# A change to a kernel

A Trainium2 kernel in Tile. Each change is traced through the code before it is run; then its result is given, and at the end why.

## The inputs

From the reference program:

~~~python
kernel_name = 'mk_conv_seq_d2_conv_nchw96_9faea7'
~~~

The reference program's inputs, by name, type and shape:

~~~text
x: float32 [32, 96, 56, 56]
L0_conv_w1: float32 [576, 96, 1, 1]
L0_conv_g1: float32 [576]
L0_conv_b1: float32 [576]
L0_conv_m1: float32 [576]
L0_conv_v1: float32 [576]
L0_conv_w2: float32 [576, 1, 3, 3]
L0_conv_g2: float32 [576]
L0_conv_b2: float32 [576]
L0_conv_m2: float32 [576]
L0_conv_v2: float32 [576]
L0_conv_se_w1: float32 [24, 576, 1, 1]
L0_conv_se_b1: float32 [24]
L0_conv_se_w2: float32 [576, 24, 1, 1]
L0_conv_se_b2: float32 [576]
L0_conv_w3: float32 [96, 576, 1, 1]
L0_conv_g3: float32 [96]
L0_conv_b3: float32 [96]
L0_conv_m3: float32 [96]
L0_conv_v3: float32 [96]
L1_conv_fdh_w: float32 [96, 1, 7, 1]
L1_conv_fdh_b: float32 [96]
L1_conv_fdw_w: float32 [96, 1, 1, 7]
L1_conv_fdw_b: float32 [96]
L1_conv_cp1_w: float32 [24, 288, 1, 1]
L1_conv_cp1_b: float32 [24]
L1_conv_cp2_w: float32 [96, 24, 1, 1]
L1_conv_cp2_b: float32 [96]
L1_conv_sdh_w: float32 [3, 1, 15, 1]
L1_conv_sdh_b: float32 [3]
L1_conv_sdw_w: float32 [3, 1, 1, 15]
L1_conv_sdw_b: float32 [3]
L1_conv_sr1_w: float32 [3, 1, 3, 3]
L1_conv_sr1_b: float32 [3]
L1_conv_sr2_w: float32 [1, 3, 1, 1]
L1_conv_sr2_b: float32 [1]
L1_conv_off_w: float32 [18, 101, 3, 3]
L1_conv_off_b: float32 [18]
L1_conv_dg1_w: float32 [50, 101, 3, 3]
L1_conv_dg1_b: float32 [50]
L1_conv_dg2_w: float32 [1, 50, 1, 1]
L1_conv_dg2_b: float32 [1]
L1_conv_base_w: float32 [96, 96, 3, 3]
L1_conv_base_b: float32 [96]
L1_conv_def_w: float32 [96, 96, 3, 3]
L1_conv_def_b: float32 [96]
L1_conv_bn_g: float32 [96]
L1_conv_bn_b: float32 [96]
~~~

## The kernel

This version passes the check below. Parts that the changes do not touch are left out, as marked.

~~~python
from contextlib import ExitStack
import concourse.bass as bass
import concourse.tile as tile
from concourse import mybir, bass_isa
from concourse._compat import with_exitstack
FP = mybir.dt.float32
I32 = mybir.dt.int32
AF = mybir.ActivationFunctionType
ALU = mybir.AluOpType
AX = mybir.AxisListType
PSUM = bass.MemoryType.PSUM
DRAM = bass.MemoryType.DRAM
MAGIC = 12582912.0
C, H, W = 96, 56, 56
HW = H * W
HID, RED = 576, 24
NCH = 5
RB = 8
NB = H // RB
NBW = RB * W
HP, WP = H + 2, W + 2
V = W // 2 + 1
UB = H // NB
CA = C + 5
CJ = CA + 3
NOFF, NTAP = 18, 9
TPE = 3, 1, 5
PD = 2
HY, WY = H + 2 * PD, W + 2 * PD
ER = 7
EW = ER * W
NBD = H // RB
BW = NBW
TS = 4
NTX = W // TS
NTH = NTX // 2
TP = TS * TS
GROUPS = ((0, 3),), ((3, 5), (5, 7))
REACH = PD
SB = TS + 2 * REACH
NS = SB * SB
KP = NTAP * TP
BC = 64
QC = 32
KA = 7
DMID = CA // 2
OFF0 = 64
MAUX = OFF0 + NOFF
MID = C // 4
PT = 2 * W
TQ = RB // 2
GP = 112
GT = BW // GP
NP = C // 2
NPB = 16
NE = 6
CG = 8
NG = C // 2 // CG
KG = 3
AHEAD = 1
READY = 1
KS = 15
TAB = HP * WP
EPS = 1e-5
HH = H // 2
HB = HH * W
SPREAD = 0.45
UNITS = [(c, 0) for c in range(4)] + [(4, None)] + [(c, 1) for c in range(4)]
def fake_quant(nc, pool, w, parts, tag):
    flat = w if len(w.shape) == 2 else w.rearrange("p a b -> p (a b)")
    n = flat.shape[1]
    mx = pool.tile([parts, 1], FP, name=f"mx_{tag}")
    nc.vector.tensor_reduce(mx, flat, AX.X, ALU.max, apply_absolute_value=True)
    top = pool.tile([parts, 1], FP, name=f"top_{tag}")
    nc.gpsimd.partition_all_reduce(top, mx, parts, bass_isa.ReduceOp.absmax)
    r127 = 1.0 / 127.0
    q0 = pool.tile([parts, 1], FP, name=f"q0_{tag}")
    nc.vector.tensor_scalar(q0, top, r127, None, ALU.mult)
    rest = pool.tile([parts, 1], FP, name=f"rest_{tag}")
    nc.vector.scalar_tensor_tensor(rest, q0, -128.0, top, ALU.mult, ALU.add)
    nc.vector.tensor_tensor(rest, rest, q0, ALU.add)
    scale = pool.tile([parts, 1], FP, name=f"scale_{tag}")
    nc.vector.scalar_tensor_tensor(scale, rest, r127, q0, ALU.mult, ALU.add)
    inv = pool.tile([parts, 1], FP, name=f"inv_{tag}")
    nc.vector.reciprocal(inv, scale)
    q = pool.tile([parts, n], FP, name=f"q_{tag}")
# ... lines 87 to 90 left out
def bn_affine(nc, pool, g, b, m, v, tag):
    shape = list(g.shape)
    std = pool.tile(shape, FP, name=f"std_{tag}")
    nc.vector.tensor_scalar(std, v, EPS, None, ALU.add)
    nc.scalar.activation(std, std, AF.Sqrt)
    nc.vector.reciprocal(std, std)
    inv = pool.tile(shape, FP, name=f"bninv_{tag}")
    nc.vector.tensor_tensor(inv, g, std, ALU.mult)
    sh = pool.tile(shape, FP, name=f"bnsh_{tag}")
    nc.vector.tensor_tensor(sh, m, inv, ALU.mult)
    nc.vector.tensor_tensor(sh, b, sh, ALU.subtract)
    return inv, sh
def bank(p):
    return p["mm"].tile([128, 512], FP, name="mm")
def hidden_constants(tc, ctx, a, p):
    nc = tc.nc
    cp = ctx.enter_context(tc.tile_pool(name="l0c", bufs=1))
    w = p["w0"] = {}
    for name, shape in (("w1", [C, HID]), ("w2", [128, NCH, 9]), ("w3", [128, NCH, C])):
        w[name] = cp.tile(shape, FP, name=name)
        nc.sync.dma_start(w[name], a[name + "L"])
    for name in ("sew1", "seb1", "sew2", "seb2"):
        w[name] = cp.tile(list(a[name].shape), FP, name=name)
        nc.scalar.dma_start(w[name], a[name])
    for name, parts in (("w1", C), ("w2", 128), ("w3", 128)):
        with tc.tile_pool(name=f"fq{name}", bufs=1) as tp:
            fake_quant(nc, tp, w[name], parts, name)
    with tc.tile_pool(name="l0v", bufs=1) as tp:
        vec = tp.tile([128, 8, NCH], FP, name="vec")
        nc.scalar.dma_start(vec, a["hidvec"])
        vec3 = tp.tile([C, 4], FP, name="vec3")
        nc.scalar.dma_start(vec3, a["bn3"])
        for n, v in ((1, vec[:, :4]), (2, vec[:, 4:]), (3, vec3.unsqueeze(2))):
            inv, sh = bn_affine(nc, tp, v[:, 0], v[:, 1], v[:, 2], v[:, 3], n)
            for key, t in ((f"inv{n}", inv), (f"sh{n}", sh)):
                w[key] = cp.tile(list(t.shape), FP, name=key)
                nc.vector.tensor_copy(w[key], t)
    p["hp"] = [cp.tile([128, HH + 2, WP], FP, name=f"hp{i}") for i in range(2)]
# ... lines 129 to 131 left out
def expand(nc, p, xts, unit):
    w = p["w0"]
    ch, half = unit
# ... lines 135 to 138 left out
    w1 = w["w1"][:, ch * 128 : min(HID, ch * 128 + 128)]
    def piece(parts, row0, rows):
        pt = bank(p)
        for p0, hf in parts:
            r0 = row0 - 1 + hf
            nc.tensor.matmul(pt[p0 : p0 + w1.shape[1], : rows * W], w1, xts[hf][:, r0 * W : (r0 + rows) * W],
                             start=True, stop=True)
        lo = parts[0][0]
        hi = parts[-1][0] + w1.shape[1]
        nc.scalar.activation(h1[lo:hi, row0 : row0 + rows, 1 : 1 + W],
                             pt[lo:hi, : rows * W].rearrange("p (h w) -> p h w", h=rows), AF.Silu,
                             bias=sh[lo:hi], scale=inv[lo:hi])
# ... lines 151 to 161 left out
        for rows in (ER + 1, ER, ER, ER):
# ... lines 163 to 165 left out
def diagonals(nc, p):
    v = p["vp"].tile([128, NTAP, NTH, 2, TP], FP, name="v")
    v = v.rearrange("p k t s n -> p (k t s n)")[:, : NCH * len(TPE) * 128].rearrange("p (c k m) -> p c k m", c=NCH, m=128)
    for ch in range(NCH):
        for i, k in enumerate(TPE):
            nc.scalar.mul(v[:, ch, i], p["w"]["ident"], p["w0"]["w2"][:, ch, k : k + 1])
    return v
def hidden(tc, p, x, xn, h2d, pooled, defer):
    nc = tc.nc
    w = p["w0"]
    def rows_of(x, half):
        xt = p["xt"].tile([C, (HH + 1) * W], FP, name="xt")
        r0 = half * (HH - 1)
        nc.sync.dma_start(xt, x[:, r0 : r0 + HH + 1].rearrange("c h w -> c (h w)"))
        return xt
    xts = p.pop("xts", None) or [rows_of(x, 0), rows_of(x, 1)]
    for _ in expand(nc, p, xts, UNITS[0]):
        yield
    def finish(u, acc):
        ch = UNITS[u][0]
        flat = acc.rearrange("p h w -> p (h w)")
        nc.scalar.activation(flat, flat, AF.Silu, bias=w["sh2"][:, ch : ch + 1], scale=w["inv2"][:, ch : ch + 1],
                             accum_out=pooled[:, u : u + 1])
        nc.scalar.dma_start(h2d[u], flat)
    before = None
    for u, (ch, half) in enumerate(UNITS):
        h1 = p["h1"]
        more = expand(nc, p, xts, UNITS[u + 1]) if u + 1 < len(UNITS) else iter(())
        if xn is not None and u in (5, 8):
            p.setdefault("xts", []).append(rows_of(xn, int(u == 8)))
        acc = p["acch"].tile([128, HH, W], FP, name="acch")
        rows_of_tap = lambda dy: (int(half == 0 and dy == 0), HH - int(half == 1 and dy == 2))
        diag = p.get("diag")
        taps = [k for k in (4, 0, 1, 2, 3, 5, 6, 7, 8) if diag is None or k not in TPE]
        parts = []
        if diag is not None:
            for r0 in range(0, HH, ER):
                pt = bank(p)[:, :EW].rearrange("p (h w) -> p h w", h=ER)
                for i, k in enumerate(TPE):
                    dy, dx = divmod(k, 3)
                    lo, hi = rows_of_tap(dy)
                    lo, hi = max(r0, lo), min(r0 + ER, hi)
                    nc.tensor.matmul(pt[:, lo - r0 : hi - r0], diag[:, ch, i], h1[:, dy + lo : dy + hi, dx : dx + W],
                                     start=(i == 0), stop=(i == len(TPE) - 1))
                parts.append((slice(r0, r0 + ER), pt))
            next(more, None)
            yield
        for n, k in enumerate(taps):
            dy, dx = divmod(k, 3)
            lo, hi = rows_of_tap(dy)
            win = h1[:, dy + lo : dy + hi, dx : dx + W]
            wk = w["w2"][:, ch, k : k + 1]
            if n == 0:
                for rs, pt in parts:
                    nc.vector.scalar_tensor_tensor(acc[:, rs], win[:, rs], wk, pt, ALU.mult, ALU.add)
                if not parts:
                    nc.vector.tensor_scalar(acc, win, wk, None, ALU.mult)
            else:
                nc.vector.scalar_tensor_tensor(acc[:, lo:hi], win, wk, acc[:, lo:hi], ALU.mult, ALU.add)
            if n % 2:
# ... lines 226 to 229 left out
        for _ in more:
            pass
        before = acc
    defer(lambda: finish(len(UNITS) - 1, before))
def sigmoid(nc, out, src, bias):
    nc.scalar.activation(out, src, AF.Tanh, bias=bias, scale=0.5)
    nc.vector.tensor_scalar(out, out, 0.5, 0.5, ALU.mult, ALU.add)
def squeeze(nc, p, pooled):
    w = p["w0"]
    p1 = p["acc"].tile([128, 512], FP, name="acc")
    for u, (ch, _) in enumerate(UNITS):
        nc.tensor.matmul(p1[:RED, 0:1], w["sew1"][:, ch], pooled[:, u : u + 1],
                         start=(u == 0), stop=(u == len(UNITS) - 1))
    s1 = p["sp"].tile([RED, 1], FP, name="s1")
    nc.scalar.activation(s1, p1[:RED, 0:1], AF.Silu, bias=w["seb1"], scale=1.0 / HW)
    yield
    for ch in range(NCH):
        nc.tensor.matmul(p1[:, 8 + ch : 9 + ch], w["sew2"][:, ch], s1, start=True, stop=True)
    s2 = p["sp"].tile([128, NCH], FP, name="s2")
    nc.vector.tensor_tensor(s2, p1[:, 8 : 8 + NCH], w["seb2"], ALU.add)
    nc.scalar.activation(s2, s2, AF.Tanh, scale=0.5)
    nc.vector.tensor_scalar(s2, s2, 0.5, 0.5, ALU.mult, ALU.add)
    w3s = p["w3s"].tile([128, NCH, C], FP, name="w3s")
    nc.vector.tensor_tensor(w3s, w["w3"], s2.unsqueeze(2).to_broadcast([128, NCH, C]), ALU.mult)
    p["w3scaled"] = w3s
    yield
def project_loads(nc, p, x, h2d, q):
    half, n0 = divmod(q * EW, HB)
    terms = [(u, ch, slice(0, 128)) for u, (ch, hf) in enumerate(UNITS) if hf == half]
    terms.append((4, 4, slice(64 * half, 64 * half + 64)))
    rows = []
    for u, ch, ps in terms:
        hq = p["hq"].tile([128, EW], FP, name="hq")
        nc.sync.dma_start(hq[ps], h2d[u, ps, n0 : n0 + EW])
        rows.append((ch, ps, hq))
    return rows
def residual_load(nc, p, x, q):
    xr = p["xc"].tile([C, EW], FP, name="xc")
    nc.gpsimd.dma_start(xr, x[:, q * ER : (q + 1) * ER].rearrange("c h w -> c (h w)"))
    return xr
def project(nc, p, rows):
    w, w3s = p["w0"], p["w3scaled"]
    pt = bank(p)
    for i, (ch, ps, hq) in enumerate(rows):
        nc.tensor.matmul(pt[:C, :EW], w3s[ps, ch], hq[ps], start=(i == 0), stop=(i == NCH - 1))
    o = p["o"].tile([C, EW], FP, name="o")
    nc.scalar.activation(o, pt[:C, :EW], AF.Identity, bias=w["sh3"], scale=w["inv3"])
    return o
def dft_mag(nc, p, src, gate=None):
    w = p["w"]
    hwc = src.rearrange("c (h w) -> h c w", h=H)
    s1 = p["s1p"].tile([2 * W, NP, 2 * V], FP, name="s1")
    if gate is None:
        parts = p["sq"].tile([2 * W, 2, NPB * V], FP, name="sq")[:, :, : NG * W].rearrange("p k (g w) -> p k g w", g=NG)
    x2s = []
    def load(g):
        if g < NG:
            x2 = p["x2"].tile([2 * H, CG, W], FP, name="x2")
            for half in range(2):
                c0 = half * C // 2 + g * CG
                nc.sync.dma_start(x2[half * H : (half + 1) * H], hwc[:, c0 : c0 + CG])
            x2s.append(x2)
    def weigh(g):
        if gate is not None and g < NG:
            nc.gpsimd.tensor_tensor(x2s[g], x2s[g], gate.unsqueeze(1).to_broadcast([2 * H, CG, W]), ALU.mult)
    def sums(g):
        sq = bank(p)[: 2 * H, : CG * W].rearrange("h (c w) -> h c w", c=CG)
        nc.scalar.activation(sq, x2s[g], AF.Square)
        for k, t in enumerate((x2s[g], sq)):
            nc.vector.tensor_reduce(parts[:, k, g], t.rearrange("h c w -> h w c"), AX.X, ALU.add)
    for g in range(3):
        load(g)
    for _ in range(2):
        yield
    weigh(0)
    weigh(1)
    yield
    if gate is not None:
        yield
    for g in range(NG):
        pt = bank(p)
        for i in range(CG // 2):
            nc.tensor.matmul(pt[: 2 * W, i * 4 * V : (i + 1) * 4 * V],
                             x2s[g][:, 2 * i : 2 * i + 2, :].rearrange("h c w -> h (c w)"), w["FU"],
                             start=True, stop=True)
        if gate is None:
            sums(g)
        weigh(g + 2)
        load(g + 3)
        nc.scalar.copy(s1.rearrange("p (h q) u -> p h q u", h=2)[:, :, g * CG // 2 : (g + 1) * CG // 2],
                       pt[: 2 * W, : 2 * CG * V].rearrange("p (q h u) -> p h q u", h=2, u=2 * V))
        yield
    if gate is None:
        p["sums"] = p["sp"].tile([2 * H, 2, W], FP, name="sums")
        nc.vector.tensor_reduce(p["sums"], parts.rearrange("p k g w -> p k w g"), AX.X, ALU.add)
    mag = s1[:, :, :V]
    for j in range(0, NP, NPB):
        n = NPB * V
        sq = p["sq"].tile([2 * W, 2, n], FP, name="sq")
        cos, sin = s1[:, j : j + NPB, :V], s1[:, j : j + NPB, V:]
        for part, first, second in ((0, (0, cos), (1, sin)), (1, (0, sin), (2, cos))):
            pt = bank(p)
            for k, (g, m) in enumerate((first, second)):
                nc.tensor.matmul(pt[: 2 * W, :n].rearrange("p (q u) -> p q u", q=NPB), w["GV"][:, g], m,
                                 start=(k == 0), stop=(k == 1))
            nc.scalar.activation(sq[:, part], pt[: 2 * W, :n], AF.Square)
        nc.vector.tensor_tensor(mag[:, j : j + NPB], sq[:, 0].rearrange("p (q u) -> p q u", q=NPB),
                                sq[:, 1].rearrange("p (q u) -> p q u", q=NPB), ALU.add)
        yield
    nc.scalar.activation(mag, mag, AF.Sqrt)
    p["magnitude"] = mag
def resized_spectrum(nc, p, mag, name, scale=None):
    m2 = p["sp"].tile([2 * W, V], FP, name=f"m_{name}")
    if scale is not None:
        nc.vector.tensor_tensor(mag, mag, scale.unsqueeze(2).to_broadcast([2 * W, NP, V]), ALU.mult)
    nc.vector.tensor_reduce(m2, mag.rearrange("p q u -> p u q"), AX.X, ALU.add)
    yield
    pf = p["acc"].tile([128, 512], FP, name="acc")
    nc.tensor.matmul(pf[:V, : 2 * W], m2, p["w"]["RT2"], start=True, stop=True)
    rs = p["sp"].tile([V, 2, W], FP, name=name)
    nc.scalar.copy(rs.rearrange("p m w -> p (m w)"), pf[:V, : 2 * W])
    p["resized"] = rs
    yield
def attend(tc, p, b, x, h2d, pooled, x1, given=False):
    nc = tc.nc
    w = p["w"]
    if not given:
        rows = [project_loads(nc, p, x, h2d, 0)]
        yield from squeeze(nc, p, pooled)
        rows.append(project_loads(nc, p, x, h2d, 1))
        for _ in range(2):
            yield
        for q in range(H // ER):
            xr = residual_load(nc, p, x, q)
            o = project(nc, p, rows.pop(0))
            yield
            if q + 2 < H // ER:
                rows.append(project_loads(nc, p, x, h2d, q + 2))
            nc.gpsimd.tensor_tensor(o, o, xr, ALU.add)
            nc.gpsimd.dma_start(x1[:, q * EW : (q + 1) * EW], o)
            yield
    yield
    yield from dft_mag(nc, p, x1)
    mag = p["magnitude"]
    s3 = p["sp"].tile([H, 2, W], FP, name="s3")
    pm = p["acc"].tile([128, 512], FP, name="acc")
    nc.tensor.matmul(pm[:H, : 2 * W], w["fold"], p["sums"].rearrange("p k w -> p (k w)"), start=True, stop=True)
    nc.scalar.activation(s3[:, 1], pm[:H, W : 2 * W], AF.Sqrt, bias=w["eps6"][:H], scale=1.0 / C)
    nc.scalar.mul(s3[:, 0], pm[:H, :W], 1.0 / C)
    yield
    yield from resized_spectrum(nc, p, mag, "fe")
    fe = p["resized"]
    mas = p["sp"].tile([2 * W, 2, NP], FP, name="mas")
    edge = p["sp"].tile([2 * W, NP, NE], FP, name="edge")
    nc.vector.tensor_copy(edge[:, :, :4], mag[:, :, :4])
    nc.vector.tensor_copy(edge[:, :, 4:5], mag[:, :, V - 1 : V])
    nc.vector.tensor_reduce(edge[:, :, 5:], mag, AX.X, ALU.add)
    for m in range(2):
        we = p["sp"].tile([2 * W, NP, NE], FP, name="we")
        nc.vector.tensor_tensor(we, edge, w["wa"][:, m], ALU.mult)
        nc.vector.tensor_reduce(mas[:, m], we, AX.X, ALU.add)
    qs = p["sp"].tile([2 * W, 2, 3, NP], FP, name="qs")
    for m in range(2):
        nc.vector.tensor_tensor(qs[:, m], mas[:, m].unsqueeze(1).to_broadcast([2 * W, 3, NP]), w["wb"][:, m], ALU.mult)
    nc.vector.tensor_tensor(qs[:, 0], qs[:, 0], qs[:, 1], ALU.add)
    yield
    pc = p["acc"].tile([128, 512], FP, name="acc")
    for k in range(3):
        nc.tensor.matmul(pc[:NP, 8 + 2 * k : 10 + 2 * k], qs[:, 0, k], w["two"], start=True, stop=True)
    g = p["sp"].tile([NP, 3, 2], FP, name="g")
    nc.scalar.copy(g.rearrange("p k c -> p (k c)"), pc[:NP, 8:14])
    yield
    for n in range(6):
        k, c = divmod(n, 2)
        nc.tensor.matmul(pc[: 2 * MID, 0:1], w["cp1"][:, k, c], g[:, k, c : c + 1], start=(n == 0), stop=(n == 5))
    c1 = p["sp"].tile([2 * MID, 1], FP, name="c1")
    nc.scalar.activation(c1, pc[: 2 * MID, 0:1], AF.Relu, bias=w["cp1b"])
    yield
    nc.tensor.matmul(pc[:C, 1:2], w["cp2"], c1[:MID], start=True, stop=True)
    c2 = p["sp"].tile([2 * MID, 2 * W], FP, name="c2")
    nc.vector.tensor_scalar(c2, w["twoT"], c1, None, ALU.mult)
    ca = p["ca"].tile([C, 1], FP, name="ca")
    sigmoid(nc, ca, pc[:C, 1:2], w["half"]("cp2_b", C))
    p["ca", b] = ca
    yield
    nc.tensor.matmul(pc[: 2 * W, 64 : 64 + NP], c2, w["cp2X"], start=True, stop=True)
    cx = p["sp"].tile([2 * W, NP], FP, name="cx")
    nc.vector.tensor_tensor(cx, pc[: 2 * W, 64 : 64 + NP], w["cp2bX"], ALU.add)
    nc.scalar.activation(cx, cx, AF.Tanh, scale=0.5)
    nc.vector.tensor_scalar(cx, cx, 0.5, 0.5, ALU.mult, ALU.add)
    p1 = p["acc"].tile([128, 512], FP, name="acc")
    t1 = p["sp"].tile([W, 3, H], FP, name="t1")
    for m in range(3):
        t = p1[:W, m * H : (m + 1) * H]
        if m < 2:
            nc.tensor.matmul(t, s3[:, m], w["thT"][:, m], start=True, stop=True)
        else:
            nc.tensor.matmul(t, fe[:, 0], w["thT"][:V, 2], start=True, stop=False)
            nc.tensor.matmul(t, fe[:, 1], w["thM"], start=False, stop=True)
        nc.scalar.activation(t1[:, m], t, AF.Identity, bias=w["sdh_b"](m, W))
    yield
    p2 = p["acc"].tile([128, 512], FP, name="acc")
    s4 = p["s4"][b % 2]
    for m in range(3):
        nc.tensor.matmul(p2[:H, m * W : (m + 1) * W], t1[:, m], w["twT"][:, m], start=True, stop=True)
        nc.scalar.activation(s4[:, m, 1 : 1 + W], p2[:H, m * W : (m + 1) * W], AF.Identity, bias=w["sdw_b"](m, H))
    yield
    p3 = p["acc"].tile([128, 512], FP, name="acc")
    r = p["sp"].tile([H, 3, W], FP, name="r")
    for m in range(3):
        for dx in range(3):
            nc.tensor.matmul(p3[:H, m * W : (m + 1) * W], w["tv"][:, m, dx], s4[:, m, dx : dx + W],
                             start=(dx == 0), stop=(dx == 2))
        nc.scalar.activation(r[:, m], p3[:H, m * W : (m + 1) * W], AF.Relu, bias=w["sr1_b"](m, H))
    sa = p["sp"].tile([H, W], FP, name="sa")
    nc.vector.tensor_scalar(sa, r[:, 0], w["sr2_w"](0, H), None, ALU.mult)
    for m in (1, 2):
        nc.vector.scalar_tensor_tensor(sa, r[:, m], w["sr2_w"](m, H), sa, ALU.mult, ALU.add)
    p4 = p["acc"].tile([128, 512], FP, name="acc")
    nc.tensor.matmul(p4[: 2 * H, :W], w["dup"], sa, start=True, stop=True)
    sa = p["sp"].tile([2 * H, W], FP, name="sa2")
    sigmoid(nc, sa, p4[: 2 * H, :W], w["half"]("sr2_b", 2 * H))
    yield
    sad = p["dp"].tile([1, HW], FP, name="sad")
    nc.gpsimd.dma_start(sad.rearrange("o (h w) -> (o h) w", h=H), sa[:H])
    p["sa", b] = sad
    yield
    yield from dft_mag(nc, p, x1, sa)
    yield
    yield from resized_spectrum(nc, p, p["magnitude"], "fy", cx)
    fy = p["resized"]
    pz = p["acc"].tile([128, 512], FP, name="acc")
    for m in range(2):
        nc.tensor.matmul(pz[:H, H : H + W], w["rows2"][:, m], fy[:, m], start=(m == 0), stop=(m == 1))
    fq = p["sp"].tile([H, W], FP, name="fq")
    nc.scalar.copy(fq, pz[:H, H : H + W])
    yield
    fqd = p["dp"].tile([1, H, W], FP, name="fqd")
    nc.gpsimd.dma_start(fqd.rearrange("o h w -> (o h) w"), fq)
    p["fq", b] = fqd
def load_rows(nc, p, yp, b, x1, r0, r1):
    rows = yp[:C, PD + r0 : PD + r1, PD : PD + W]
    nc.sync.dma_start(rows, x1.rearrange("c (h w) -> c h w", h=H)[:, r0:r1])
    sab = p["q2"].tile([C, RB, W], FP, name="sab")[:, : r1 - r0]
    nc.gpsimd.dma_start(sab, p["sa", b].rearrange("o (h w) -> o h w", h=H)[:, r0:r1].to_broadcast([C, r1 - r0, W]))
    return rows, sab
def attend_rows(nc, p, b, rows, sab):
    nc.vector.scalar_tensor_tensor(rows, rows, p["ca", b], sab, ALU.mult, ALU.mult)
def load_freq(nc, p, yp, b, r0, r1):
    nc.sync.dma_start(yp[CA - 1 : CA, PD + r0 : PD + r1, PD : PD + W], p["fq", b][:, r0:r1])
def conv3(nc, out, weights, yp, channels, j):
    view = out.rearrange("p (h w) -> p h w", h=RB)
    for k in range(NTAP):
        dy, dx = divmod(k, 3)
        r0 = j * RB + dy + PD - 1
        nc.tensor.matmul(view, weights[:, k], yp[:channels, r0 : r0 + RB, dx + PD - 1 : dx + PD - 1 + W],
                         start=(k == 0), stop=(k == NTAP - 1))
def aux_conv(nc, p, yp, j):
    w = p["w"]
    pa = bank(p)
    conv3(nc, pa[:MAUX, :BW], w["aux"], yp, CA, j)
    hid = p["hid"].tile([DMID, BW], FP, name="hid")
    nc.scalar.activation(hid, pa[:DMID, :BW], AF.Relu, bias=w["dg1b"])
    return hid, pa[OFF0 : OFF0 + NOFF, :BW]
def joint_conv(nc, p, yp, j):
    w = p["w"]
    pa = bank(p)
    conv3(nc, pa[:, :BW], w["joint"], yp, CJ, j)
    hid = p["hid"].tile([DMID, BW], FP, name="hid")
    nc.scalar.activation(hid, pa[:DMID, :BW], AF.Relu, bias=w["dg1b"])
    yb = p["yb"].tile([C, BW], FP, name="yb")
# ... lines 501 to 503 left out
    for k in range(NTAP):
        dy, dx = divmod(k, 3)
        r0 = j * RB + dy + PD - 1
        nc.tensor.matmul(pb[k % 2 * BC : (k % 2 + 1) * BC, :BW].rearrange("p (h w) -> p h w", h=RB), w["base"][:, k],
                         yp[:C, r0 : r0 + RB, dx + PD - 1 : dx + PD - 1 + W], start=(k < 2), stop=(k > NTAP - 3))
    yield
    nc.scalar.activation(yb[:BC], pb[:BC, :BW], AF.Identity, bias=w["cv"]("base_b")[:BC])
    yield
    nc.vector.tensor_tensor(yb[:BC], yb[:BC], pb[BC:, :BW], ALU.add)
def offsets(nc, p, yp, j, top, hids, ybs, hds):
    w = p["w"]
    joint = joint_conv(nc, p, yp, j)
    hid, yb, pa = next(joint)
    hids.append(hid)
    ybs.append(yb)
    at = p["off"].tile([NOFF, NTX, 2, TP], FP, name="at")
    for s in range(2):
# ... lines 521 to 523 left out
    od = p["dp"].tile([NTX, 2, NOFF, TP], FP, name="od")
# ... lines 525 to 530 left out
    next(joint, None)
    nc.vector.tensor_reduce(top, at.rearrange("o t s p -> o (t s p)"), AX.X, ALU.max, apply_absolute_value=True)
    for _ in range(4):
        yield
    ht = p["ht"].tile([SB * NTX, 4, KP], FP, name="ht")
    src = od.rearrange("t s o p -> t (s o p)").unsqueeze(0).to_broadcast([SB, NTX, 4 * KP])
    nc.sync.dma_start(ht.rearrange("q n k -> q (n k)"), src)
    for _ in range(6):
        yield
# ... lines 540 to 542 left out
    hd = p["dp"].tile([4, SB, NTX, KP], FP, name="hd")
    nc.scalar.dma_start(hd.rearrange("x i t n -> (i t) x n"), ht)
    hds.append(hd)
def weights_load(nc, p, hd, h):
    src = hd.rearrange("n i t k -> n i (t k)")[:, :, h * NTH * KP : (h + 1) * NTH * KP]
    wc = p["wc"].tile([2 * NS, NTH * KP], FP, name="wc")
    wr = p["wr"].tile([2 * NS, NTH * KP], FP, name="wr")
    for s in range(2):
        ps = slice(s * NS, (s + 1) * NS)
        nc.sync.dma_start(wc[ps], src[2 * s].unsqueeze(0).to_broadcast([SB, SB, NTH * KP]))
        nc.sync.dma_start(wr[ps], src[2 * s + 1].unsqueeze(1).to_broadcast([SB, SB, NTH * KP]))
    return wc, wr
def weights(nc, wc, wr):
    nc.vector.tensor_tensor(wc, wc, wr, ALU.mult)
    return wc
def block_channels(nc, p, yp, j, h):
    yt = p["yt"].tile([2 * NS, NTH, C], FP, name="yt")
    yb = p["ybl"].tile([C, NTH, 2, SB, SB], FP, name="ybl")
    src = yp[:C, j * RB : j * RB + SB, h * NTH * TS : h * NTH * TS + SB]
# ... lines 562 to 565 left out
        pt = bank(p)
# ... lines 567 to 571 left out
def sample_tiles(nc, p, yt, s, v, group):
    pts = [(bank(p), bank(p)) for _ in group]
    for (lo, hi), pt in zip(group, pts):
        for t in range(lo, hi):
            for k in range(2):
                ps = slice(k * NS, (k + 1) * NS)
                nc.tensor.matmul(pt[k][:C, (t - lo) * KP : (t - lo + 1) * KP], yt[ps, t], s[ps, t * KP : (t + 1) * KP],
                                 start=True, stop=True)
    for (lo, hi), pt in zip(group, pts):
        for k in range(2):
            nc.scalar.copy(v[:C, :, lo:hi, k].rearrange("c k t p -> c t k p"),
                           pt[k][:C, : (hi - lo) * KP].rearrange("c (t k p) -> c t k p", t=hi - lo, k=NTAP))
def pack(nc, v):
    for i in range(3):
        nc.scalar.copy(v[C:, 1 + 2 * i : 3 + 2 * i], v[i * QC : (i + 1) * QC, KA:])
def deform(nc, p, pd, v, h):
    out = pd[:C, :BW].rearrange("c (q w) -> c q w", q=RB)[:, :, h * W // 2 : (h + 1) * W // 2]
    for k in range(KA):
        ks = slice(0, 128 if k else C)
        nc.tensor.matmul(out.rearrange("c q (t x) -> c t q x", x=TS), p["w"]["def"][ks, k],
                         v[ks, k].rearrange("c t s (r x) -> c t (s r) x", r=TS),
                         start=(k == 0), stop=(k == KA - 1))
def gate_of(nc, p, hid):
    pg = bank(p)
    nc.tensor.matmul(pg[:C, :BW], p["w"]["dg2"], hid, start=True, stop=True)
    gate = p["q1"].tile([C, BW], FP, name="gate")
    nc.scalar.activation(gate, pg[:C, :BW], AF.Tanh, bias=p["w"]["half"]("dg2_b", C), scale=0.5)
    return gate
def base_conv(nc, p, j, yp):
    pb = bank(p)
    conv3(nc, pb[:C, :BW], p["w"]["base"], yp, C, j)
    yb = p["q1"].tile([C, BW], FP, name="yb")
    nc.scalar.activation(yb, pb[:C, :BW], AF.Identity, bias=p["w"]["cv"]("base_b"))
    return yb
def combine(nc, p, j, pd, yb, gate, st):
    z = p["q2"].tile([C, BW], FP, name="z")
    nc.vector.scalar_tensor_tensor(z, pd[:C, :BW], p["w"]["cv"]("def_b"), yb, ALU.add, ALU.subtract)
    nc.vector.scalar_tensor_tensor(z, gate, 1.0, z, ALU.add, ALU.mult)
    nc.vector.scalar_tensor_tensor(z, z, 0.5, yb, ALU.mult, ALU.add)
    nc.vector.bn_stats(st[:, j], z)
    return z
def constants(tc, ctx, a, p, gather=False):
    nc = tc.nc
    cp = ctx.enter_context(tc.tile_pool(name="l1c", bufs=1))
    w = p["w"] = {}
    p["cp"] = cp
    def load(name, key=None, bcast=None):
        src = a[name]
        shape = list(src.shape)
        if bcast:
            shape[0] = bcast
            src = src.to_broadcast(shape)
        t = cp.tile(shape, FP, name=f"c_{name}")
        nc.scalar.dma_start(t, src)
        w[key or name] = t
        return t
# ... lines 628 to 655 left out
    hv = cp.tile([2 * H, 3], FP, name="halves")
# ... lines 657 to 661 left out
    w["dg2"] = cp.tile([DMID, C], FP, name="dg2r")
    nc.vector.tensor_copy(w["dg2"], dg2.to_broadcast([DMID, C]))
    w["one"] = cp.tile([NTX * SB, 1], FP, name="one")
    nc.gpsimd.memset(w["one"], 1.0)
    w["eps6"] = cp.tile([128, 1], FP, name="eps6")
    nc.gpsimd.memset(w["eps6"], 1e-6)
    wa = cp.tile([2 * W, 2, NP, NE], FP, name="wa")
    wb = cp.tile([2 * W, 2, 3, NP], FP, name="wb")
    gb = cp.tile([C, 3], FP, name="gbias")
    with tc.tile_pool(name="l1w", bufs=1) as wp:
        def temp(name, bcast=None):
            src = a[name]
            shape = [bcast or src.shape[0]] + list(src.shape[1:])
            t = wp.tile(shape, FP, name=f"t_{name}")
            nc.scalar.dma_start(t, src.to_broadcast(shape) if bcast else src)
            return t
        ap, bp, fdh, fdw = temp("apad", 2 * W), temp("bpad"), temp("fdhX"), temp("fdwX")
        ta = wp.tile([2 * W, NP, NE], FP, name="ta")
        tb = wp.tile([2 * W, 3, NP], FP, name="tb")
        for m in range(2):
            for d in range(7):
                first = d == 0
                oa, ob = (wa[:, m], wb[:, m]) if first else (ta, tb)
                nc.vector.tensor_tensor(oa, ap[:, m, d].unsqueeze(1).to_broadcast([2 * W, NP, NE]),
                                        fdh[:, :, d : d + 1].to_broadcast([2 * W, NP, NE]), ALU.mult)
                nc.vector.tensor_tensor(ob, bp[:, m, :, d : d + 1].to_broadcast([2 * W, 3, NP]),
                                        fdw[:, :, d].unsqueeze(1).to_broadcast([2 * W, 3, NP]), ALU.mult)
                if not first:
                    nc.vector.tensor_tensor(wa[:, m], wa[:, m], ta, ALU.add)
                    nc.vector.tensor_tensor(wb[:, m], wb[:, m], tb, ALU.add)
        fw, bs = temp("fdw"), temp("bsum", C)
        for k in range(3):
            j7 = wp.tile([C, 7], FP, name="j7")
# ... lines 695 to 697 left out
        pr = p["acc"].tile([128, 512], FP, name="acc")
        for k in range(3):
            nc.tensor.matmul(pr[: 2 * MID, 0:1], cpw[:, k], gb[:, k : k + 1], start=(k == 0), stop=(k == 2))
        w["cp1b"] = cp.tile([2 * MID, 1], FP, name="cp1bias")
        nc.vector.tensor_tensor(w["cp1b"], pr[: 2 * MID, 0:1], cb, ALU.add)
    w["wa"], w["wb"] = wa, wb
    thT = cp.tile([H, 3, H], FP, name="thT")
    twT = cp.tile([W, 3, W], FP, name="twT")
    tv = cp.tile([H, 3, 3, H], FP, name="tv")
    thM = cp.tile([V, H], FP, name="thM")
    with tc.tile_pool(name="l1b", bufs=1) as wp:
        shift, mirror = (wp.tile(list(a[k].shape), FP, name=k) for k in ("shift", "mirror"))
        nc.scalar.dma_start(shift, a["shift"])
        nc.scalar.dma_start(mirror, a["mirror"])
        def band(out, key, taps, of=shift, rows=H):
            for n, (i, s) in enumerate(taps):
                if n == 0:
                    nc.vector.tensor_scalar(out, of[:, s : s + H], w[key](i, rows), None, ALU.mult)
                else:
                    nc.vector.scalar_tensor_tensor(out, of[:, s : s + H], w[key](i, rows), out, ALU.mult, ALU.add)
        for m in range(3):
            band(thT[:, m], "sdh_w", [(m * KS + d, d) for d in range(KS)])
# ... lines 720 to 724 left out
def padded(nc, p, a, images):
    cp = p["cp"]
    yps = [cp.tile([CJ, HY, WY], FP, name=f"yp{i}") for i in range(images)]
    for t in yps:
        nc.gpsimd.memset(t, 0.0)
        nc.sync.dma_start(t[C : C + 4, PD : PD + H, PD : PD + W], a["coord"])
        nc.sync.dma_start(t[CA:, PD : PD + H, PD : PD + W], a["place"])
    p["s4"] = [cp.tile([H, 3, WP], FP, name=f"s4_{i}") for i in range(2)]
    for t in p["s4"]:
        nc.gpsimd.memset(t, 0.0)
    return yps
def pools(tc, ctx, p, space, sizes):
    for name, bufs in sizes:
        kw = {"space": space} if space else {}
        p[name] = ctx.enter_context(tc.tile_pool(name=f"l1{name}", bufs=bufs, **kw))
def layers(tc, a, dp, x1d, zd, stats, far):
    nc = tc.nc
    B = x1d.shape[0]
    with ExitStack() as ctx:
        p = {"tc": tc, "dp": ctx.enter_context(tc.tile_pool(name="l1d", bufs=3, space=DRAM))}
        pools(tc, ctx, p, PSUM, (("mm", 6), ("acc", 1), ("pd", 1)))
        hidden_constants(tc, ctx, a, p)
        constants(tc, ctx, a, p)
        yp, = padded(nc, p, a, 1)
        top = p["cp"].tile([NOFF, NBD + 1], FP, name="top")
        nc.gpsimd.memset(top, 0.0)
        pools(tc, ctx, p, None, (("xt", 2), ("acch", 2), ("pl", 2), ("w3s", 1), ("hq", 9), ("o", 2), ("x2", 3),
                                 ("ca", 2), ("s1p", 1), ("xc", 2), ("sp", 1), ("sq", 1), ("q1", 2), ("q2", 2), ("hid", 3), ("yb", 4),
                                 ("off", 1), ("st", 2), ("ht", 1), ("wc", READY + AHEAD + 1), ("wr", AHEAD + 1), ("yt", 2), ("ybl", 1),
                                 ("vp", 2)))
        def first(b):
            if b >= B:
                return iter(())
            h2d = p["dp"].tile([len(UNITS), 128, HB], FP, name="h2d")
            pooled = p["pl"].tile([128, len(UNITS)], FP, name="pooled")
            held[b] = h2d, pooled
            return hidden(tc, p, a["x"][b], a["x"][b + 1] if b + 1 < B else None, h2d, pooled, lambda end: later.append((slot + 3, end)))
        def second(b):
            if b >= B:
                return iter(())
            h2d, pooled = held.pop(b)
            return attend(tc, p, b, a["x"][b], h2d, pooled, x1d[b])
        streams, later = [], []
        slot = 0
        def flush():
            while later:
                later.pop(0)[1]()
# ... lines 772 to 779 left out
        def beside(steps):
            nonlocal due, n_ahead
            for _ in steps:
                due += SPREAD
                while n_ahead < due:
                    n_ahead += 1
                    next(ahead, None)
                yield
        for _ in beside(second(0)):
# ... lines 789 to 791 left out
        def start(b, length):
            streams[:] = [[second(b + 1), 0, n_second, slot + 3, slot + length - 8],
                          [first(b + 2), 0, n_first, slot, slot + length]]
        def pump():
            nonlocal slot
            slot += 1
            for st in streams:
                due = st[2] * min(1.0, (slot - st[3]) / (st[4] - st[3]))
                while st[1] < due:
                    st[1] += 1
                    next(st[0], None)
            later.sort(key=lambda e: e[0])
            while later and later[0][0] <= slot:
                later.pop(0)[1]()
        def drain():
            for st in streams:
                for _ in st[0]:
                    pass
        filled = {}
        def refill(b, upto):
            upto = min(H, upto)
            r = filled.get(("y", b), 0)
            while ("sa", b) in p and r < upto:
                r1 = min(upto, r + RB)
                args = load_rows(nc, p, yp, b, x1d[b], r, r1)
                later.append((slot + 4, lambda args=args: attend_rows(nc, p, b, *args)))
                r = filled["y", b] = r1
            r = filled.get(("fq", b), 0)
            if ("fq", b) in p and r < upto:
                load_freq(nc, p, yp, b, r, upto)
                filled["fq", b] = upto
        def store(b, j, z):
            nc.gpsimd.dma_start(zd[b][:, j * BW : (j + 1) * BW], z)
        def join(n, pd, gate, st):
            b, j = bands[n]
            z = combine(nc, p, j, pd, ybs[n], gate, st)
            later.append((slot + 7, lambda: store(b, j, z)))
            if j == NBD - 1:
                nc.vector.bn_aggr(stats[:, b], st)
        def end_half(n, h, v, gate, st):
            if h == 0:
                pds[n] = p["pd"].tile([128, 512], FP, name="pd")
            deform(nc, p, pds[n], v, h)
            if h:
                pd = pds.pop(n)
                later.append((slot + 2, lambda: join(n, pd, gate, st)))
        ends, pds = [], {}
        def fill():
            for r in range(RB, H + 1, RB):
                refill(0, r)
                flush()
                yield
        for _ in beside(fill()):
# ... lines 845 to 847 left out
        def find(n):
            return offsets(nc, p, yp, bands[n][1], top[:, n % NBD : n % NBD + 1], hids, ybs, hds)
# ... lines 850 to 852 left out
        for _ in ahead:
# ... lines 854 to 858 left out
        def prepare(upto):
            nonlocal n_loads
            while n_loads < min(upto, 2 * len(hds)):
                n, m = divmod(n_loads, 2)
                loads.append(weights_load(nc, p, hds[n], m))
                n_loads += 1
        prepare(READY + AHEAD)
        for _ in range(READY):
# ... lines 867 to 869 left out
        for n, (b, j) in enumerate(bands):
            if j == 0:
                st = p["st"].tile([C, NBD, 6], FP, name="st")
# ... lines 873 to 879 left out
            for h in range(2):
                v = p["vp"].tile([128, NTAP, NTH, 2, TP], FP, name="v")
# ... lines 882 to 915 left out
        every = p["cp"].tile([NOFF, 1], FP, name="every")
        nc.gpsimd.partition_all_reduce(every, top[:, NBD:], NOFF, bass_isa.ReduceOp.max)
        nc.vector.tensor_scalar(far, every, (SB - 1) / 2, None, ALU.is_gt)
def locate(nc, p, yp, j):
    w = p["w"]
    hid, pa = aux_conv(nc, p, yp, j)
    off = p["off"].tile([NOFF, BW], FP, name="off")
# ... lines 923 to 927 left out
    px = p["ix"].tile([GP, GT, NTAP, 2], FP, name="px")
# ... lines 929 to 935 left out
    fl = p["ix"].tile([GP, GT * NTAP * 2], FP, name="fl")
    nc.vector.tensor_scalar(fl, pxf, MAGIC, MAGIC, ALU.add, ALU.subtract)
    up = p["ix"].tile([GP, GT * NTAP * 2], FP, name="up")
    nc.vector.tensor_tensor(up, fl, pxf, ALU.is_gt)
    nc.vector.tensor_tensor(fl, fl, up, ALU.subtract)
    wxy = p["ix"].tile([GP, GT * NTAP, 2, 2], FP, name="wxy")
# ... lines 942 to 944 left out
    wq = p["ix"].tile([GP, GT * NTAP, 2, 2], FP, name="wq")
# ... lines 946 to 949 left out
    fi = p["ix"].tile([GP, GT * NTAP], FP, name="fi")
    nc.vector.scalar_tensor_tensor(fi, flv[:, :, 1], float(WP), flv[:, :, 0], ALU.mult, ALU.add)
    idx = p["ix"].tile([GP, GT * NTAP], I32, name="idx")
    nc.vector.tensor_scalar(idx, fi, float(WP + 1), None, ALU.add)
    return hid, wq, idx
def sample_table(nc, p, table, wq, idx, v, t):
    w = p["w"]
    sm = p["smp"].tile([GP, NTAP, C], FP, name="sm")
    for k0 in range(0, NTAP, KG):
        gt = p["gp"].tile([GP, KG, 4 * C], FP, name="gt")
        n0 = t * NTAP + k0
        for k in range(KG):
            nc.gpsimd.indirect_dma_start(
                out=gt[:, k, :], out_offset=None, in_=table,
                in_offset=bass.IndirectOffsetOnAxis(ap=idx[:, n0 + k : n0 + k + 1], axis=0))
        g4 = gt.rearrange("p k (f c) -> p (k f) c", f=4)
        wt = wq.rearrange("p n a f -> p (n a f)")[:, n0 * 4 : (n0 + KG) * 4]
        nc.vector.tensor_tensor(g4, g4, wt.unsqueeze(2).to_broadcast([GP, KG * 4, C]), ALU.mult)
        nc.vector.tensor_tensor(gt[:, :, : 2 * C], gt[:, :, : 2 * C], gt[:, :, 2 * C :], ALU.add)
        nc.vector.tensor_tensor(sm[:, k0 : k0 + KG], gt[:, :, :C], gt[:, :, C : 2 * C], ALU.add)
        pt = bank(p)
        for k in range(KG):
            nc.tensor.transpose(pt[:C, k * GP : (k + 1) * GP], sm[:, k0 + k], w["ident"][:GP, :GP])
        nc.scalar.copy(v[:, k0 : k0 + KG, t * GP : (t + 1) * GP],
                       pt[:C, : KG * GP].rearrange("c (k n) -> c k n", k=KG))
def attend_table(nc, p, yp, table, x1, q):
    cols = slice(q * NBW, (q + 1) * NBW)
    sab = p["q2"].tile([C, NBW], FP, name="sabq")
    nc.sync.dma_start(sab, p["sa", 0][:, cols].to_broadcast([C, NBW]))
    yq = p["xc"].tile([C, NBW], FP, name="xc")
    nc.sync.dma_start(yq, x1[:, cols])
    nc.vector.scalar_tensor_tensor(yq, yq, p["ca", 0], sab, ALU.mult, ALU.mult)
    nc.scalar.copy(yp[:C, PD + q * RB : PD + (q + 1) * RB, PD : PD + W], yq.rearrange("c (h w) -> c h w", h=RB))
    tab = table.rearrange("(r c) (k o) -> r c k o", r=HP, k=4)
    pt = bank(p)
    for t in range(TQ):
        nc.tensor.transpose(pt[:PT, t * C : (t + 1) * C], yq[:, t * PT : (t + 1) * PT], p["w"]["ident"][:C, :C])
    yt = p["q2"].tile([PT, TQ, C], FP, name="yt")
    nc.scalar.copy(yt.rearrange("p t c -> p (t c)"), pt[:PT, : TQ * C])
    for k in range(4):
        dr, dc = divmod(k, 2)
        for r2 in range(2):
            r0 = q * RB + r2 + 1 - dr
            nc.scalar.dma_start(
                tab[r0 : r0 + RB - 1 : 2, 1 - dc : 1 - dc + W, k, :].rearrange("t w c -> w t c"),
                yt[r2 * W : (r2 + 1) * W])
def gather_block(tc, a, dp, x1d, zd, stats):
    nc = tc.nc
    B = x1d.shape[0]
    sd = dp.tile([B, C, 2], FP, name="sd")
    with ExitStack() as ctx:
        p = {"dp": ctx.enter_context(tc.tile_pool(name="l1d", bufs=1, space=DRAM))}
        pools(tc, ctx, p, PSUM, (("mm", 7), ("acc", 1)))
        constants(tc, ctx, a, p, True)
        yp, = padded(nc, p, a, 1)
        table = dp.tile([TAB, 4 * C], FP, name="table")
        with tc.tile_pool(name="l1z", bufs=1) as zp:
            zt = zp.tile([116, TAB * C // 116], FP, name="zt")
            nc.gpsimd.memset(zt, 0.0)
            tz = table.rearrange("(p n) f -> p (n f)", p=116)
            for i in range(4):
                nc.sync.dma_start(tz[:, i * zt.shape[1] : (i + 1) * zt.shape[1]], zt)
        pools(tc, ctx, p, None, (("x2", 3), ("ca", 1), ("s1p", 1), ("xc", 2), ("sp", 1), ("sq", 2), ("q1", 2), ("q2", 2),
                                 ("hid", 2), ("off", 1), ("ix", 2), ("vp", 1), ("gp", 4), ("smp", 2)))
        with tc.For_i(0, B, 1) as b:
            st = p["sp"].tile([C, NBD, 6], FP, name="st")
            zo = p["dp"].tile([C, HW], FP, name="zo")
            xi = p["dp"].tile([C, HW], FP, name="xi")
            nc.sync.dma_start(xi.unsqueeze(0), x1d[bass.ds(b, 1)])
            for _ in attend(tc, p, 0, None, None, None, xi, True):
                pass
            for q in range(NB):
                attend_table(nc, p, yp, table, xi, q)
            load_freq(nc, p, yp, 0, 0, H)
            for j in range(NBD):
                hid, wq, idx = locate(nc, p, yp, j)
                v = p["vp"].tile([C, NTAP, BW], FP, name="v")
# ... lines 1027 to 1031 left out
                z = combine(nc, p, j, pd, base_conv(nc, p, j, yp), gate_of(nc, p, hid), st)
                nc.sync.dma_start(zo[:, j * BW : (j + 1) * BW], z)
            mv = p["sp"].tile([C, 2], FP, name="mv")
            nc.vector.bn_aggr(mv, st)
            nc.sync.dma_start(zd[bass.ds(b, 1)], zo.unsqueeze(0))
            nc.sync.dma_start(sd[bass.ds(b, 1)].rearrange("o c n -> (o c) n"), mv)
    nc.sync.dma_start(stats, sd.rearrange("b c s -> c b s"))
def normalise(tc, a, dp, x1s, zds, stats, out):
    nc = tc.nc
    NQ, QW = 3, HW // 4
    flat = lambda t: t.rearrange("c n -> (c n)").rearrange("(p m) -> p m", p=128)
    with tc.tile_pool(name="nc", bufs=1) as cp, tc.tile_pool(name="np", bufs=4) as tp:
        cv = cp.tile([C, len(CV)], FP, name="cv")
        nc.sync.dma_start(cv, a["cvec"])
        mv = cp.tile([C, 2], FP, name="mv")
        B = len(x1s)
        nc.vector.tensor_reduce(mv, stats.rearrange("c b s -> c s b"), AX.X, ALU.add)
        nc.vector.tensor_scalar(mv, mv, 1.0 / B, None, ALU.mult)
        apart = cp.tile([C, B], FP, name="apart")
        nc.vector.tensor_scalar(apart, stats[:, :, 0], mv[:, 0:1], None, ALU.subtract)
        spread = cp.tile([C, 1], FP, name="spread")
# ... lines 1053 to 1056 left out
        four = cp.tile([C, 2, 4], FP, name="four")
        for k, v in enumerate((inv, sh)):
            nc.vector.tensor_copy(four[:, k], v.to_broadcast([C, 4]))
        fd = dp.tile([2, C, 4], FP, name="fd")
        nc.sync.dma_start(fd.rearrange("k c i -> c k i"), four)
        qv = cp.tile([128, 2, NQ], FP, name="qv")
        nc.sync.dma_start(qv, fd.rearrange("k c i -> k (c i)").rearrange("k (p j) -> p k j", p=128))
        for b in range(B):
            zt = tp.tile([128, NQ * QW], FP, name="zt")
            nc.sync.dma_start(zt, flat(zds[b]))
            xt = tp.tile([128, NQ * QW], FP, name="xt")
            nc.sync.dma_start(xt, flat(x1s[b]))
            for i in range(NQ):
                part = slice(i * QW, (i + 1) * QW)
                nc.vector.scalar_tensor_tensor(zt[:, part], zt[:, part], qv[:, 0, i : i + 1], xt[:, part], ALU.mult,
                                               ALU.add)
                nc.scalar.activation(zt[:, part], zt[:, part], AF.Relu, bias=qv[:, 1, i : i + 1])
            nc.scalar.dma_start(flat(out[b].rearrange("c h w -> c (h w)")), zt)
CV = ("fdh_b", "fdw_b", "cp2_b", "base_b", "def_b", "bn_g", "bn_b")
SV = (("sdh_w", 45), ("sdw_w", 45), ("sr1_w", 27), ("sdh_b", 3), ("sdw_b", 3), ("sr1_b", 3), ("sr2_w", 3),
      ("sr2_b", 1), ("dg2_b", 1))
@with_exitstack
def body(ctx, tc, a, out):
    nc = tc.nc
    B = a["x"].shape[0]
    dp = ctx.enter_context(tc.tile_pool(name="dram", bufs=1, space=DRAM))
    x1d = dp.tile([B, C, HW], FP, name="x1d")
    zd = dp.tile([B, C, HW], FP, name="zd")
    keep = ctx.enter_context(tc.tile_pool(name="keep", bufs=1))
    stats = keep.tile([C, B, 2], FP, name="stats")
    far = keep.tile([NOFF, 1], I32, name="far")
# ... lines 1088 to 1093 left out
def _arrays(inp):
    import numpy as np
    f = np.float32
    def chunks(v):
        t = np.concatenate([v, v[HID - 64 :]])
        return np.ascontiguousarray(np.moveaxis(t.reshape((NCH, 128) + v.shape[1:]), 0, 1))
    l0 = {k[len("L0_conv_"):]: np.asarray(v) for k, v in inp.items() if k.startswith("L0_conv_")}
    A = {"x": np.ascontiguousarray(inp["x"])}
# ... lines 1102 to 1152 left out
    two = np.eye(2)
# ... lines 1154 to 1179 left out
    at = (np.arange(W) + 0.5) * V / W - 0.5
    wt = np.maximum(0.0, 1.0 - np.abs(at[None] - np.arange(V)[:, None]))
    RT = wt / wt.sum(0)
# ... lines 1183 to 1193 left out
    one = np.ones((H, W))
# ... lines 1195 to 1203 left out
def kernel(**inputs):
# ... lines 1205 to 1211 left out
    for name, v in arrays.items():
        feeds[f"in_{name}"] = v
        a[name] = nc.dram_tensor(f"in_{name}", v.shape, mybir.dt.from_np(v.dtype), kind="ExternalInput").ap()
    out = nc.dram_tensor("out_0", inputs["x"].shape, FP, kind="ExternalOutput").ap()
# ... lines 1216 to 1220 left out
~~~

## The check

Each version is built for the chip and then run in the instruction-level simulator with its race detector on. The run must end, and the outputs must be finite and agree with the reference within bounds. A version can fail by a data race, a semaphore race, a deadlock, NaN or inf, wrong values, a read of memory that it has not written, or a refusal by the build. The simulator fills memory that was never written with NaN and refuses most reads of bytes that still belong to an earlier tile. Tile gives a tile its slot at its first write; tiles of one tag take their slots in the order in which the code first writes them, while other ready work may be reordered; a deadlock over slots is found when the kernel is built. The race detector takes semaphore waits and drains, with what follows from them, as order. Queue order serves between TensorE's matmuls and transposes, except in the row-tile case below; on another engine it does not order a compute instruction's write after an earlier compute instruction's read, whatever the distance. It also counts as data races, when nothing orders them, two engines on one PSUM bank and 32-partition quadrant, reads included; two matmuls from different row tiles of one tiling mode into one bank and quadrant; and two Pool instructions in which different Q7 cores both read or both write the same 16 partitions, the cores being counted from each operand's start partition. A wait on an engine's compute instruction covers its earlier compute instructions. Most reads of SBUF or PSUM bytes last written under another tensor's name are refused, padding included.

## Change 1, to the kernel above

~~~diff
--- before.py
+++ after.py
@@ -256,13 +256,16 @@
 def project_loads(nc, p, x, h2d, q):
     half, n0 = divmod(q * EW, HB)
     terms = [(u, ch, slice(0, 128)) for u, (ch, hf) in enumerate(UNITS) if hf == half]
-    terms.append((4, 4, slice(64 * half, 64 * half + 64)))
     rows = []
     for u, ch, ps in terms:
         hq = p["hq"].tile([128, EW], FP, name="hq")
         nc.sync.dma_start(hq[ps], h2d[u, ps, n0 : n0 + EW])
         rows.append((ch, ps, hq))
-    return rows
+    hq = p["hq"].tile([128, EW], FP, name="hq")
+    for s in range(2):
+        nc.sync.dma_start(hq[64 * s : 64 * s + 64, : EW // 2],
+                          h2d[4, 64 * half : 64 * half + 64, n0 + s * EW // 2 : n0 + (s + 1) * EW // 2])
+    return rows, hq
 def residual_load(nc, p, x, q):
     xr = p["xc"].tile([C, EW], FP, name="xc")
     nc.gpsimd.dma_start(xr, x[:, q * ER : (q + 1) * ER].rearrange("c h w -> c (h w)"))
@@ -270,8 +273,12 @@
 def project(nc, p, rows):
     w, w3s = p["w0"], p["w3scaled"]
     pt = bank(p)
+    rows, last = rows
     for i, (ch, ps, hq) in enumerate(rows):
-        nc.tensor.matmul(pt[:C, :EW], w3s[ps, ch], hq[ps], start=(i == 0), stop=(i == NCH - 1))
+        nc.tensor.matmul(pt[:C, :EW], w3s[ps, ch], hq[ps], start=(i == 0), stop=False)
+    for s in range(2):
+        ps = slice(64 * s, 64 * s + 64)
+        nc.tensor.matmul(pt[:C, s * EW // 2 : (s + 1) * EW // 2], w3s[ps, 4], last[ps, : EW // 2], start=False, stop=True)
     o = p["o"].tile([C, EW], FP, name="o")
     nc.scalar.activation(o, pt[:C, :EW], AF.Identity, bias=w["sh3"], scale=w["inv3"])
     return o
~~~

### Trace

1. The diff, hunk by hunk.
 - `project_loads`: the fifth term `(4, 4, slice(64 * half, ...))` leaves `terms`. One more `hq` tile of tag "hq" is allocated after the loop, and two sync DMAs fill its partitions 0-63 and 64-127, columns 0:196. The return becomes `(rows, hq)`.
 - `project`: unpacks the pair. The full matmuls now carry `stop=False`. The old fifth matmul, 64 rows deep and 392 columns wide, becomes two matmuls, one on partitions 0-63 into columns 0:196, the other on partitions 64-127 into columns 196:392, both in `pt`, tag "mm", one PSUM bank.

2. Geometry of the loads.
 - `ER = 7`, so `EW = 392`. `HB = 28 * 56 = 1568`. `divmod(q * EW, HB)` gives q=0: (0, 0), q=3: (0, 1176), q=4: (1, 0), q=7: (1, 1176).
 - `s * EW // 2` parses as `(s * EW) // 2`: 0 for s=0 and 196 for s=1. `(s + 1) * EW // 2` gives 196 and 392.
 - At q=7 the s=1 source is `h2d[4, 64:128, 1372:1568]`, which ends exactly at HB. Source and destination are both [64, 196]. No access leaves its tensor.

3. Does `h2d[4, 64*half ...]` hold the wanted data? The removed term read the same partitions of `h2d[4]`, over the columns `n0 : n0 + EW`. `finish` writes `h2d[u]` with all 128 partitions, u=4 being `(4, None)`. The partition range in DRAM still follows `half`; only its SBUF landing place differs. The two sources cover the same 392 columns once each. This closes on the two slices.

4. Are the weights right for the new landing place?
 - For half 0 the s=1 matmul pairs `w3s[64:128, 4]` with data of half 0; for half 1 the s=0 matmul pairs `w3s[0:64, 4]` with data of half 1.
 - `chunks` does `np.concatenate([v, v[HID - 64 :]])`: rows 576..639 repeat rows 512..575, so chunk 4 holds channels 512..575 on partitions 0-63 and again on 64-127.
 - `_arrays` is partly left out, so which arrays pass through `chunks` is not visible in full; the old code used both halves of `w3s[:, 4]` as the same channels, for half 0 and half 1, with the same output bias and scale. The SE factor `s2` is per channel and must therefore agree on both copies. The values would be the intended sum.

5. Slots of tag "hq", pool of 9.
 - Each call still makes 4 + 1 = 5 tiles: half 0 matches units 0-3, half 1 matches units 5-8. Two calls ahead make 10 tiles.
 - The tenth tile's first write waits until the first tile of q=0 is released by `project` for q=0. That matmul reads only tiles of q=0 and `w3s`, all earlier. The second DMA into the new tile uses a slot already taken by the first. No cycle appears; the count is unchanged.
 - Every later call comes after one `rows.pop(0)`, so the rotation keeps the same length.

6. Reads of unwritten bytes: the matmuls read `last[ps, : EW // 2]`, 64 partitions by 196 columns, exactly what each DMA wrote. Columns 196:392 of the tile stay unwritten and unread. Closed by the equal slices.

7. Accumulation flags in the bank.
 - i=0 has `start=True` over `pt[:96, :392]`: bits of the bank are cleared on quadrants 0-2 and set for columns 0..391. i=1..3 add. The two short matmuls with `start=False` add onto columns 0:196 and 196:392, whose bits are set.
 - Each column receives five contributions. The two short matmuls together cover all of 0:392 before ScalarE reads. Arithmetic in issue order would be right.

8. Operand legality. Both operands of each short matmul start at the same partition, 0 or 64, a legal row position, with K=64. Output is 96 partitions from 0, fp32, 196 columns inside one 2 KiB bank. Nothing for the build to refuse here.

9. What orders the two short matmuls against each other?
 - s=0: stationary `w3s[0:64, 4]`, moving `last[0:64, :196]`, so row tile at row 0 of the 64-row mode. Output bank X, partitions 0-95.
 - s=1: stationary `w3s[64:128, 4]`, moving `last[64:128, :196]`, so row tile at row 64 of the same 64-row mode. Output bank X, partitions 0-95.
 - M is 96 in both, so the column size is the same and the tiling mode is one and the same. Quadrants 0, 1 and 2 are hit by both.
 - The Trainium skill's PSUM page states that different row tiles may not access one PSUM bank at the same time and that software must synchronise them. It reports the collision error for two TensorE writes from different row tiles of one mode into one bank and quadrant, while 1-2 column outputs gave silently wrong sums. Disjoint columns do not help: the bank and quadrant count.

10. Might a wait come between them all the same? The s=1 matmul may wait on its own DMA into `hq[64:128]`. That DMA depends on the slot and on `h2d`, not on the s=0 matmul, so its completion says nothing of the s=0 matmul. No other engine sits between: the first consumer is `nc.scalar.activation(o, pt[:C, :EW], ...)`, after both. Both are TensorE, and the check gives queue order except across row tiles.

11. Comparison with the untouched lines. `sample_tiles` also issues K=64 matmuls on partition halves, but writes `pt[k]`, one bank per k. `joint_conv` splits by output partitions `pb[k % 2 * BC ...]`, which are column tiles. The old fifth matmul followed full 128-row matmuls, a different mode, and stood alone in its 64-row mode for that bank. The changed `project` is the only printed place where the two row tiles meet in one bank.

12. Neighbours: the i=3 full matmul before s=0 uses the 128-row mode, and in the next `project` the i=0 matmul goes to another "mm" tile. Neither adds a same-mode pair. ScalarE's read of `pt` depends on both short matmuls and Tile supplies that wait.

13. Weighing. Loads, slots and sums hold. The pair in step 9 is present on every one of the 8 trips of q for every image, on any schedule, first at q=0 of image 0. Forecast: the race detector is expected to report two row tiles writing one PSUM bank and quadrant with nothing ordering them, before any value comparison.

Verdict before the run: it fails with a data race (chance of passing: 4 in 100).

### Result

The version failed with a data race.

~~~text
PsumBankConflict: PSUM bank conflict (core 0): PE WRITE(mm_1033) and the earlier PE WRITE(mm_1033) both use PSUM bank 5, partitions 0-31, and nothing orders them: the earlier instruction is PE instruction #174 and engine PE is only synchronized with PE instructions through #169. PSUM collision: two Tensor Engine matmuls from different row tiles (stationary operands at SBUF partitions 0 and 64, tiling mode 64x128) write the same PSUM bank quadrant (partitions 0-95 and 0-95) without ordering. The PE array runs different row tiles of one tiling mode concurrently; on trn2 this is NRT error 1004 (PSUM_COLLISION) at 4 or more fp32 columns per matmul and silently wrong sums at 1-2 columns.
Prior Instruction I-1038 :  PE Matmult wait:S[DMAHW0_49]>=128 out=[dt.float32@mm_1033_set:[[512, 96], [1, 196]]] in=[dt.float32@hq_988_set:[[392, 64], [1, 196]], dt.float32@w3s_1015_set+384:[[480, 64], [1, 96]]] start_tensor_calc=False stop_tensor_calc=True tile_size=(64, 128) tile_position=(0, 0)  update:S[PE_49]++1
Current Instruction I-1039 :  PE Matmult wait:S[DMAHW1_49]>=128 out=[dt.float32@mm_1033_set+196:[[512, 96], [1, 196]]] in=[dt.float32@hq_988_set+25088:[[392, 64], [1, 196]], dt.float32@w3s_1015_set+31104:[[480, 64], [1, 96]]] start_tensor_calc=False stop_tensor_calc=True tile_size=(64, 128) tile_position=(64, 0)  update:S[PE_49]++1
~~~

## Trying a fix

Step 9 found it: I-1038 (row tile 0, columns from 0) and I-1039 (row tile 64, columns from 196) both write `mm_1033`, bank 5. A repair must give each row tile its own bank; each column half can accumulate whole in one.

~~~diff
--- before.py
+++ after.py
@@ -273,13 +273,14 @@
 def project(nc, p, rows):
     w, w3s = p["w0"], p["w3scaled"]
-    pt = bank(p)
     rows, last = rows
-    for i, (ch, ps, hq) in enumerate(rows):
-        nc.tensor.matmul(pt[:C, :EW], w3s[ps, ch], hq[ps], start=(i == 0), stop=False)
+    o = p["o"].tile([C, EW], FP, name="o")
     for s in range(2):
+        pt = bank(p)
+        cols = slice(s * EW // 2, (s + 1) * EW // 2)
+        for i, (ch, ps, hq) in enumerate(rows):
+            nc.tensor.matmul(pt[:C, : EW // 2], w3s[ps, ch], hq[ps, cols], start=(i == 0), stop=False)
         ps = slice(64 * s, 64 * s + 64)
-        nc.tensor.matmul(pt[:C, s * EW // 2 : (s + 1) * EW // 2], w3s[ps, 4], last[ps, : EW // 2], start=False, stop=True)
-    o = p["o"].tile([C, EW], FP, name="o")
-    nc.scalar.activation(o, pt[:C, :EW], AF.Identity, bias=w["sh3"], scale=w["inv3"])
+        nc.tensor.matmul(pt[:C, : EW // 2], w3s[ps, 4], last[ps, : EW // 2], start=False, stop=True)
+        nc.scalar.activation(o[:, cols], pt[:C, : EW // 2], AF.Identity, bias=w["sh3"], scale=w["inv3"])
     return o
 def dft_mag(nc, p, src, gate=None):
~~~

Each `mm` tile now meets one row tile of the 64-row mode, after full-depth matmuls whose queue order already served in the old code. Reuse of a bank waits for its ScalarE read. Each column still gets its five terms. The new risk is one more `mm` tile per `project` call in a pool of 6, but each is evacuated before the next is written, so a slot deadlock is unlikely. A fault hidden behind the first one remains possible. Chance of passing: 90 in 100.

The patched version passed the check.

The pass bears out that separate banks cure the fault: the load and both short matmuls stay, and the values agree (the patched version was not run on a chip). It costs a second bank and a second activation per call, and eight full-depth matmuls instead of four. "each is evacuated before the next is written" is false: the second bank's matmuls need not wait for the first activation. "A repair must give each row tile its own bank" is too strict as to the collision: a wait or an explicit drain between the two short matmuls would order them as well. No other printed place needs mending.

## Why change 1 failed

The check lets queue order serve between TensorE instructions except across row tiles, and the Trainium skill's PSUM page leaves that synchronisation to software; disjoint columns do not separate a bank and quadrant. Before the change the single 64-row matmul stood alone of its mode in the bank. A chip would be harmed: the page reports error 1004 at 4 or more fp32 columns for such a pair, and each matmul here writes 196.

The trace in hindsight. The forecast was right, and step 9 decided it. Step 10 was borne out: the printed waits are on DMA semaphores alone. Recounted: `EW` 392, `HB` 1568, last source slice 1372:1568, five `hq` tiles per call, ten against nine slots, 8 trips of q. Step 4 rested partly on the left-out `_arrays`; the patched version keeps that pairing of weights and data, and its values agree with the reference. The same run bears out steps 2, 3 and 6, whose loads it keeps. Step 5, on a deadlock over slots, and step 8 are borne out by the build. Step 7 was not tested as written, since the patched version gives each column half its own bank and its own accumulation. No second fault showed.

To carry over. When two matmuls of one tiling mode use different row tiles, such as those at SBUF partitions 0 and 64, check that their outputs share no PSUM bank and 32-partition quadrant, or that a wait or an explicit drain orders them, since disjoint columns of one bank and quadrant still collide.
